# A change to a kernel

A Trainium2 kernel in raw Bass. Each change is traced through the code before it is run; then its result is given, and at the end why.

## The inputs

The reference program's inputs, by name, type and shape:

~~~text
L0_attn_x: float32 [2, 2048, 256]
L0_attn_means: float32 [8, 256]
L0_attn_prompt_weight: float32 [16, 256]
L0_attn_x_proj_weight: float32 [64, 256]
L0_attn_dt_projs_weight: float32 [256, 32]
L0_attn_dt_projs_bias: float32 [256]
L0_attn_A_logs: float32 [256, 16]
L0_attn_Ds: float32 [256]
L0_ffn_w_gate: float32 [256, 8]
L0_ffn_w1: float32 [8, 256, 512]
L0_ffn_w3: float32 [8, 256, 512]
L0_ffn_w2: float32 [8, 512, 256]
~~~

## The kernel

This version passes the check below. Parts that the changes do not touch are left out, as marked.

~~~python
from contextlib import ExitStack
import concourse.bass as bass
from concourse import mybir
F32 = mybir.dt.float32
U32 = mybir.dt.uint32
I32 = mybir.dt.int32
ALU = mybir.AluOpType
ACT = mybir.ActivationFunctionType
AX = mybir.AxisListType.X
P = 128
BATCH, LEN, D = 2, 2048, 256
TOK = BATCH * LEN
NT = TOK // P
KC = D // P
NB = 8
NS, DTR = 16, 32
NX = DTR + 2 * NS
E, H = 8, 512
HC = H // P
ROWW = D + 1
FT = (2 * TOK) // P + E - 1
FTP = FT + 1
CH = 512
NCH = TOK // CH
CPB = LEN // CH
TPC = CH // P
DG = 32
G = D // DG
NH = 4
RING = 4
SPI = G
SCAN_STEPS = (3, 4, 6, 7)
# ... lines 33 to 42 stand in the diff
    with ExitStack() as ctx:
        def sb(name, shape, dt=F32):
            return ctx.enter_context(nc.sbuf_tensor(name, shape, dt))
        def sem(name):
            return ctx.enter_context(nc.semaphore(name))
        def dram(name, shape):
            return nc.dram_tensor(name, shape, F32, kind="Internal").ap()
        xs_d = dram("xs_d", [TOK, D + 1])
# ... lines 51 to 57 stand in the diff
        dd = late[:, 0:2048].rearrange("p (s r c) -> p s r c", s=2, r=2)
        w1 = sb("w1", [P, E * KC * H])
        w3 = sb("w3", [P, E * KC * H])
        oh_b = [w3[:, h * GRP * 2 * FTP:(h + 1) * GRP * 2 * FTP].rearrange("p (t a j) -> p t a j", t=GRP, a=2)
                for h in range(HOT)]
        oh_a = [w3[:, 3456 + h * GRP * P:3456 + (h + 1) * GRP * P].rearrange("p (t j) -> p t j", t=GRP) for h in range(HOT)]
        spare = w3[:, 6528:7040]
# ... lines 65 to 72 left out
        w2x = sb("w2x", [P, NT * ROWW])
        w2 = w2x[:, 0:E * HC * D]
# ... lines 75 to 78 left out
        idb = sb("idb", [P, TPC], U32)
        ids = sb("ids", [P, NT], U32)
        state = sb("state", [P, G * NH])
        keep = sb("keep", [P, NCH + 1])
# ... lines 83 to 96 stand in the diff
        ye = pool[:, 2560:3072].rearrange("p (s c) -> p s c", s=2)
        flat = ring[:, :, :, :].rearrange("p a b c -> p (a b c)")
        def prep_buffers(v, el1, osort):
            return dict(xsr=v[:, 0:TPC * (D + 1)].rearrange("p (t c) -> p t c", c=D + 1),
                        xd=v[:, 2056:2056 + CH // 2], el=[v[:, 2568:3080], el1],
                        dd=[v[:, 3080 + 1024 * h:4104 + 1024 * h].rearrange("p (k c) -> p k c", k=2) for h in range(KC)],
                        osort=osort)
        osort = [sb("osort0", [NB, CH])[:, :], sb("osort1", [NB, CH])[:, :]]
        prep = [prep_buffers(pool, late[:, 3072:3584], osort[0]),
                prep_buffers(flat, flat[:, 5128:5640], osort[1])]
        ut = [v.rearrange("p (k c) -> p k c", k=KC) for v in (pool[:, 1032:2056], flat[:, 1032:2056], flat[:, 6144:7168])]
# ... lines 108 to 115 left out
        pos_a = sb("pos_a", [P, NT], U32)
        xin = ring[:, :, :, :].rearrange("p a b c -> p (a b c)").rearrange("p (t c) -> p t c", c=D)
        tmp = bc[:, :, :, :, :].rearrange("p a b c d -> p (a b c d)")
        room = [[tmp, 0, 2 * 2 * NH * CH], [late, 0, 4096]]
        def cut(n, parts=P):
            r = room[0] if room[0][1] + n <= room[0][2] else room[1]
            a = r[1]
            r[1] += n
            assert r[1] <= r[2]
            return r[0][0:parts, a:a + n]
# ... lines 126 to 132 stand in the diff
        lgT = cut(P)
        nat = cut(D * 3 + 64)
        stats = cut(2 * TPC * 6).rearrange("p (t c) -> p t c", c=6)
        mv = cut(2 * TPC * 2).rearrange("p (t c) -> p t c", c=2)
# ... lines 137 to 186 left out
        pd = fb[1]
        pt = ps("pt", 512)
        py = ps("py", 512)
        pz = py
        rows_ps = [(fa[0][:, :], fb[0][:, :]), (pb[:, 0:512], pb[:, 512:1024])]
# ... lines 192 to 210 stand in the diff
            eng.sem_inc(S["passed"], 1)
        def unit_index(chunk, g):
            return chunk * G + g
        def expert_turn(c, s):
            scans = len([m for m in SCAN_STEPS if m <= s])
            if isinstance(c, int) and c == 0:
                return s
            return c * (SPI + TPC) + (s + scans - TPC)
        REST_TURN = SPI * NCH + TPC * (NCH - 1)
# ... lines 220 to 226 left out
        def _(sp):
# ... lines 228 to 230 left out
            with sp.Fori(1, NCH // 2) as i:
                for h in range(2):
                    sp.wait_ge(x_sem[h], 16 * i)
                    apart(sp)
                    sp.dma_start(xin[:, bass.ds(8 * i + 4 * h, TPC), :],
# ... lines 236 to 242 stand in the diff
                sp.dma_start(acc_v[q], xin[:, TPC * q:TPC * q + TPC, :]).then_inc(S["acc_put"], 16)
            for e in range(E):
                load_up(e, w1, w1_in)
            sp.wait_ge(S["pad_ready"], 1)
            sp.dma_start(xn_d[TOK:TOK + P, :], pad).then_inc(S["xn_put"], 16)
            xn_v = xn_d[0:TOK, :].rearrange("(q j p) d -> q p j d", p=P, j=TPC)
            for q in range(NCH):
                sp.wait_ge(S[f"ln_rows{q % 2}"], TPC * (q // 2 + 1))
                sp.dma_start(xn_v[q], row[:, TPC * q:TPC * q + TPC, 0:D]).then_inc(S["xn_put"], 16)
            xs_v = xs_d.rearrange("(q j p) c -> q p j c", p=P, j=TPC)
            def load_sorted(c):
                sp.wait_ge(S[f"xs_put{c // CPB}"], 16 * NT // BATCH)
                if c >= 2:
# ... lines 256 to 264 stand in the diff
                    sp.dma_start(dd_d[D * c + P * h:D * c + P * h + P, :],
                                 prep[c % 2]["dd"][h].rearrange("p k c -> p (k c)")).then_inc(S[f"dd_put{c % 2}{h}"], 16)
            def store_bc(c):
                sp.wait_ge(S["pr_xd"], c + 1)
# ... lines 269 to 279 stand in the diff
                    apart(sp)
                    sp.wait_ge(S["du_put"], unit_index(c, g) - 1)
                apart(sp)
                for q in range(P // DG):
                    sp.dma_start(dd[DG * q:DG * q + DG, g % 2, :, :].rearrange("p k c -> p (k c)"),
                                 dd_d[bass.ds(unit_index(c, g) * DG, DG), :]).then_inc(dd_in[g % 2], 16)
            def load_bc(c, parity, quarters=range(P // DG)):
                for q in quarters:
                    for r in range(2):
                        n = r * NS + NH * q
                        src = bc_d[bass.ds(c, 1), n:n + NH, :].rearrange("o n c -> o (n c)").to_broadcast([DG, NH * CH])
                        sp.dma_start(bc[DG * q:DG * q + DG, parity, r, :, :] if isinstance(parity, int) else
                                     bc[DG * q:DG * q + DG, bass.ds(parity, 1), r, :, :], src).then_inc(S["bc_in"], 16)
            def load_down(e):
                sp.dma_start(w2[:, e * HC * D:(e + 1) * HC * D].rearrange("p (k d) -> p k d", k=HC),
                             w2_in[e].rearrange("(k p) d -> p k d", p=P)).then_inc(S["w2_in"], 16)
            load_sorted(0)
            sp.wait_ge(S["acc_put"], 16 * NCH)
            sp.wait_ge(S["ln_rows0"], NT // 2)
            sp.wait_ge(S["ln_rows1"], NT // 2)
            load_sorted(1)
# ... lines 301 to 327 stand in the diff
                    load_bc(0, 0, [c - 2])
                if c == 3:
                    for h in range(KC):
                        sp.wait_ge(S[f"dd_put0{h}"], 16)
                    load_dd(0, 0)
                    load_dd(0, 1)
            for n in range(KC * 2):
# ... lines 335 to 344 stand in the diff
                        load_dd(c, s)
                    if s == 3:
                        if not isinstance(c, int):
                            sp.wait_ge(S["hc_done"], G * c)
                            apart(sp)
                        sp.wait_ge(S["bc_in"], 128 * (c + 1))
# ... lines 351 to 375 stand in the diff
            po.memset(ident[:, :], 0.0).then_inc(S["pool_step"], 1)
            po.memset(fold[:, :], 0.0).then_inc(S["pool_step"], 1)
            po.memset(tri, 1.0).then_inc(S["pool_step"], 1)
            po.wait_ge(S["pool_step"], 3)
            po.affine_select(out=ident[:, :], in_=ident[:, :], compare_op=ALU.not_equal, fill=1.0, base=0,
                             pattern=[[-1, P]], channel_multiplier=1).then_inc(S["pool_const"], 1)
            for q in range(P // DG):
                po.affine_select(out=fold[:, :], in_=fold[:, :], compare_op=ALU.not_equal, fill=1.0, base=-DG * q,
                                 pattern=[[-1, DG]], channel_multiplier=1).then_inc(S["pool_step"], 1)
# ... lines 385 to 387 left out
            po.iota(row_u.bitcast(I32)[:, :, D:D + 1], [[P, NT], [0, 1]], base=0, channel_multiplier=1).then_inc(S["pool_const"], 1)
# ... lines 389 to 393 left out
            po.iota(c512, [[CH, NCH]], base=0, channel_multiplier=0, allow_small_or_imprecise_dtypes=True).then_inc(S["pool_const"], 1)
            po.iota(iota512[:, :], [[1, CH]], base=0, channel_multiplier=0, allow_small_or_imprecise_dtypes=True).then_inc(S["pool_const"], 1)
            def scatter(dst, index, t, done):
                po.indirect_dma_start(dst[:, :], bass.IndirectOffsetOnAxis(ap=index[:, t:t + 1], axis=0),
                                      row[:, t, 0:dst.shape[1]], None).then_inc(done, 16)
            for i in range(NCH // 2):
                po.wait_ge(S["ln_stats"], i + 1)
                for t in range(2 * TPC * i + TPC, 2 * TPC * (i + 1)):
                    po.tensor_scalar(row[:, t, 0:D], xin[:, t, :], mean[:, t:t + 1], rstd[:, t:t + 1], ALU.subtract,
                                     ALU.mult).then_inc(S["ln_rows1"], 1)
            po.wait_ge(S["ln_rows1"], NT // 2)
            po.wait_ge(S["pad_ready"], 1)
            po.dma_start(out[TOK:TOK + P, :], pad).then_inc(S["added"], 16)
            po.wait_ge(S["pos_ready"], 1)
            po.wait_ge(S["ln_rows0"], NT // 2)
# ... lines 409 to 411 left out
            def gather(j, slot):
                fixed = isinstance(j, int)
                po.wait_ge(meta_in[slot % 2], 16 * (j // 2 + 1) if fixed else 8 * j + (16 if slot % 2 == 0 else 8))
                if not fixed:
                    apart(po)
                if not fixed or j >= 4:
                    po.wait_ge(S["xtr_done"], j - 3)
                if not fixed:
                    apart(po)
                po.indirect_dma_start(xr[slot % 4], None, xn_d[:, :],
                                      bass.IndirectOffsetOnAxis(ap=meta.bitcast(U32)[:, slot, 0:1], axis=0)).then_inc(xr_in[slot % 4], 16)
            po.wait_ge(S["xn_put"], 16 * (NCH + 1))
            po.wait_ge(S["pr_tr"], NCH - 1)
            po.wait_ge(S["pr_ids"], NCH - 1)
            gather(0, 0)
            gather(1, 1)
            for h in range(KC):
                po.wait_ge(S[f"dd_put0{h}"], 16 * NCH // 2)
            gather(2, 2)
            gather(3, 3)
            def add_expert(turn, j, slot, parity):
# ... lines 433 to 437 left out
                po.indirect_dma_start(out[:, :], bass.IndirectOffsetOnAxis(ap=meta.bitcast(U32)[:, slot, 0:1], axis=0),
                                      ye[:, parity, :], None, compute_op=ALU.add).then_inc(S["added"], 16)
# ... lines 440 to 448 left out
            def turn(c):
                for s in range(SPI):
# ... lines 451 to 453 left out
                    po.wait_ge(S["h_ready"], unit_index(c, s) + 1)
                    if not isinstance(c, int):
                        apart(po)
                    for half in range(2):
# ... lines 458 to 461 left out
                        ins = po.tensor_tensor(r, r, c_rows, ALU.mult)
                    ins.then_inc(S["hc_done"], 1)
# ... lines 464 to 467 left out
            for i, (kind, n) in enumerate(REST_ADDS):
                if kind == "expert":
                    if n + 4 < FT:
                        gather(n + 4, (n + 4) % SPI)
                    add_expert(REST_TURN + i, n, n % SPI, n % 2)
# ... lines 473 to 476 left out
        def _(ac):
            for group, name in ((((mnat, means_in), (pnat, prompt_in), (xpnat, xproj_in),
                                  (dtnat, dtw_in.rearrange("(k p) r -> p k r", p=P)),
# ... lines 480 to 486 stand in the diff
                for dst, src in group:
                    ac.dma_start(dst, src).then_inc(S[name], 16)
            ac.wait_ge(S["const_in"], 16 * CONST_LOADS)
# ... lines 490 to 492 left out
            ac.copy(xprojT[:, :, :].rearrange("p k c -> p (k c)"), pt[:, 0:128]).then_inc(S["small_cp"], 1)
            ac.copy(wg[:, :, 0:NB], pt[:, 128:144].rearrange("p (k r) -> p k r", k=KC)).then_inc(S["small_cp"], 1)
            ac.copy(mT, pt[:, 144:160].rearrange("p (k r) -> p k r", k=KC)).then_inc(S["small_cp"], 1)
            ac.copy(pT, pt[:, 160:192].rearrange("p (k r) -> p k r", k=KC)).then_inc(S["small_cp"], 1)
            for at in (0, NX):
                ac.copy(dtwT[at:at + DTR, :], pt[at:at + DTR, 192:448]).then_inc(S["small_cp"], 1)
            ac.wait_ge(S["ln_mm"], 2)
            ac.wait_ge(S["dve_const"], 1)
            ac.copy(cpT[:, DTR + NS:NX], py[0:NB, 0:NS]).then_inc(S["cp_ready"], 1)
            def deviation(i):
                ac.wait_ge(S["ln_var"], i + 1)
                ac.activation(sd, rt, ACT.Sqrt).then_inc(S["ln_sd"], 1)
            deviation(0)
            for q in range(NCH):
# ... lines 507 to 509 left out
                for k, src in enumerate((fa[q % 2], fb[q % 2])):
                    ac.copy(xnT[:, q % 2, k, :], src[:, :]).then_inc(S["ln_ev"], 1)
# ... lines 512 to 514 left out
                ac.copy(lgT, pt[:, 0:P]).then_inc(S["ln_lgt"], 1)
            ac.wait_ge(S["sqrt_v"], 1)
            ac.activation(rn, var, ACT.Sqrt, scale=float(D)).then_inc(S["sqrt_done"], 1)
# ... lines 518 to 520 left out
            ac.wait_ge(S["const2_in"], 16 * CONST2_LOADS)
            ac.activation(aneg[:, :], aneg[:, :], ACT.Exp).then_inc(S["aneg_exp"], 1)
            def take_u(c):
                ac.wait_ge(S["pr_tr"], c + 1)
# ... lines 525 to 531 stand in the diff
                xd = prep[c % 2]["xd"]
                ac.wait_ge(S["pr_x"], c + 1)
                if c >= 2:
# ... lines 535 to 537 left out
                ac.copy(xd, x_ps[c % 2]).then_inc(S["pr_xd"], 1)
# ... lines 539 to 554 left out
            def exps(c, g):
                u = unit_index(c, g)
                ac.wait_ge(dd_in[g % 2], 64 * (c * (G // 2) + g // 2 + 1))
                if isinstance(c, int) and c == 0 and g == 0:
                    for h in range(KC):
                        ac.wait_ge(S[f"dd_put1{h}"], 16 * NCH // 2)
                    ac.wait_ge(S["pr_re"], KC * NCH)
                if not (isinstance(c, int) and c == 0 and g < RING):
                    ac.wait_ge(S["sum_done"], u - RING + 1)
                for n in range(NH):
                    ins = ac.activation(ring[:, g % RING, n, :], dd[:, g % 2, 0, :], ACT.Exp,
                                        scale=aneg[:, NH * g + n:NH * g + n + 1])
                ins.then_inc(S["exp_done"], 1)
            def put_du(c, g):
                if not (isinstance(c, int) and c == 0 and g == 0):
                    ac.wait_ge(S["dbu_done"], 2 * unit_index(c, g))
                ac.copy(pd[:, :], dd[:, g % 2, 1, :]).then_inc(S["du_put"], 1)
            def take_y(c, g, last=False):
                u = unit_index(c, g)
                ac.wait_ge(S["ytr_done"], u + 1)
                if not last:
                    ac.wait_ge(S["sum_done"], u + 2)
                if g == 0 and not (isinstance(c, int) and c == 0):
                    ac.wait_ge(S["yb_done"], c)
                ac.copy(ya[:, :, DG * g:DG * g + DG], pz[:, 384:512].rearrange("p (j d) -> p j d", j=TPC)).then_inc(S["ya_done"], 1)
            def hand_over(c):
                ac.wait_ge(S["ya_done"], G * (c + 1))
                ac.wait_ge(S["added"], landed(expert_turn(c, SCAN_STEPS[-1]) - 1))
                ac.copy(idb[:, :], ids[:, bass.ds(c * TPC, TPC)]).then_inc(S["idb_done"], 1)
                ac.wait_ge(S["idb_done"], c + 1)
                ac.copy(yb[:, :, :].rearrange("p t c -> p (t c)"), ya[:, :, :].rearrange("p t c -> p (t c)")).then_inc(S["yb_done"], 1)
            def take_sum(c, g):
                u = unit_index(c, g)
                ac.wait_ge(S["sum_done"], u + 1)
                if not (isinstance(c, int) and c == 0 and g == 0):
                    ac.wait_ge(S["ytr_done"], u)
                ac.copy(y1[:, :], pz[:, 256:384]).then_inc(S["y1_done"], 1)
            def weigh(g):
                ac.wait_ge(S["oh_b_done"], g + 1)
                for t in range(GRP):
                    at = GRP * g + t
# ... lines 596 to 607 stand in the diff
                softplus_abs(c)
                softplus_exp(c)
                if c + 1 < NCH:
                    take_x(c + 1)
                softplus_ln(c)
            ac.wait_ge(S["aneg_exp"], 2)
            def evac_xt(j, parity, bank=pt):
                ac.wait_ge(S["xtr_done"], j + 1)
                ac.copy(xt[:, parity, :], bank[:, 0:D]).then_inc(S["xt_done"], 1)
            def tanh(j, parity):
                ac.wait_ge(S["a_done"], j + 1)
                ac.activation(sg[:, parity, :], fa[parity][:, :], ACT.Tanh, scale=0.5).then_inc(S["tanh_done"], 1)
            def evac_ht(j):
                ac.wait_ge(S["htr_done"], j + 1)
                ac.copy(ht, pt[:, :]).then_inc(S["ht_done"], 1)
            def evac_y(j, parity, slot, turn):
                ac.wait_ge(S["w2_done"], j + 1)
                if turn is not None:
                    ac.wait_ge(S["added"], landed(turn))
                ac.activation(ye[:, parity, :], py[:, 0:D], ACT.Copy, scale=meta[:, slot, 1:2]).then_inc(S["ye_done"], 1)
# ... lines 628 to 631 left out
            def take_units(c, k):
# ... lines 633 to 639 left out
                elif not (isinstance(c, int) and c == 0):
                    take_sum(c - 1, k + G - 2)
            def turn(c):
                exps(c, 0)
                for s in range(SPI):
                    j = SPI * c + 1 + s
                    tanh(j, (s + 1) % 2)
                    put_du(c, s)
                    evac_ht(j - 1)
                    take_units(c, s)
                    ac.wait_ge(S["b_done"], j)
                    evac_xt(j + 1, s % 2)
                    if s + 1 < SPI:
                        exps(c, s + 1)
                    if s == 2 and not isinstance(c, int):
                        hand_over(c - 1)
                    evac_y(j - 1, s % 2, s, expert_turn(c, s - 2) if s >= 2 else
                           None if isinstance(c, int) else expert_turn(c - 1, SPI - 1) - (1 - s))
            for n in range(2):
                ac.wait_ge(S[f"bc_put{n}"], 32 * NCH // 2)
            turn(0)
            with ac.Fori(1, NCH) as c:
                turn(c)
            def turn_of(j):
                return REST_TURN + REST_ADDS.index(("expert", j)) if j >= SPI * NCH else expert_turn(NCH - 1, j - SPI * (NCH - 1))
            for j in REST:
                tanh(j, j % 2)
                evac_ht(j - 1)
                if j - REST[0] < 3:
                    take_units(NCH, j - REST[0])
                if j + 1 < FT:
                    ac.wait_ge(S["b_done"], j)
                    evac_xt(j + 1, (j + 1) % 2, pd if j - REST[0] >= 3 else pt)
                if j - REST[0] == 2:
                    hand_over(NCH - 1)
                evac_y(j - 1, (j - 1) % 2, (j - 1) % SPI, turn_of(j - 3))
            evac_ht(FT - 1)
            evac_y(FT - 1, (FT - 1) % 2, (FT - 1) % SPI, turn_of(FT - 3))
        @block.vector
        def _(ve):
            chained = [0]
            def link(ins, base=0):
                chained[0] += 1
                ins.then_inc(S["chain"], 1)
                ve.wait_ge(S["chain"], base + chained[0])
            ve.memset(wg[:, :, 2 * NB:DG], 0.0)
            ve.memset(pad, 0.0).then_inc(S["pad_ready"], 1)
# ... lines 687 to 691 left out
            ve.wait_ge(S["const_in"], 16 * CONST_LOADS)
            ve.tensor_tensor_reduce(mjunk, mnat, mnat, 1.0, 0.0, ALU.mult, ALU.add, msum).then_inc(S["norm_sq"], 1)
# ... lines 694 to 696 left out
            ve.tensor_scalar(mnrm, mnat, mrec, None, ALU.mult).then_inc(S["norm_ready"], 1)
            before_ln = chained[0]
            LN_LINKS = 7
            with ve.Fori(0, NCH // 2) as i:
                base = i * LN_LINKS
                q8 = 2 * TPC * i
                for h in range(2):
                    ve.wait_ge(x_sem[h], 16 * (i + 1))
                    for t in range(TPC * h, TPC * h + TPC):
                        ins = ve.bn_stats(stats[:, t, :], xin[:, bass.ds(q8 + t, 1), :].rearrange("p o d -> p (o d)"))
                link(ins, base)
                apart(ve)
                for t in range(2 * TPC):
                    ins = ve.bn_aggr(mv[:, t, :], stats[:, t, :])
# ... lines 711 to 713 left out
                ve.tensor_scalar(rt, mv[:, :, 1], EPS_LN, None, ALU.add).then_inc(S["ln_var"], 1)
                ve.wait_ge(S["ln_var"], i + 1)
                ve.wait_ge(S["ln_sd"], i + 1)
# ... lines 717 to 720 left out
                link(ve.tensor_tensor(rs, rs, sd, ALU.mult), base)
                ve.tensor_copy(rstd[:, bass.ds(q8, 2 * TPC)], rs).then_inc(S["ln_stats"], 1)
                for t in range(TPC):
                    ve.tensor_scalar(row[:, bass.ds(q8 + t, 1), 0:D].rearrange("p o d -> p (o d)"),
                                     xin[:, bass.ds(q8 + t, 1), :].rearrange("p o d -> p (o d)"),
                                     mv[:, t, 0:1], rs[:, t:t + 1], ALU.subtract, ALU.mult).then_inc(S["ln_rows0"], 1)
            assert chained[0] - before_ln == LN_LINKS
            chained[0] = before_ln + LN_LINKS * (NCH // 2)
            ve.wait_ge(S["ln_rows0"], NT // 2)
# ... lines 730 to 738 stand in the diff
            def over_t(v):
                return v.rearrange("p (o k) -> p o k", o=1).to_broadcast([P, NT, NB])
            def first_largest(src, top, onehot):
                link(ve.tensor_reduce(top, src, AX, ALU.max))
                link(ve.tensor_tensor(eq, src, over_k(top), ALU.is_equal))
                link(ve.tensor_tensor(eq, eq, over_t(km8), ALU.mult))
# ... lines 745 to 783 left out
            ve.tensor_tensor(prf[:, 1, :], pr, mx, ALU.mult).then_inc(S["probs_ready"], 1)
# ... lines 785 to 823 left out
            ve.tensor_scalar(aneg[:, :], aneg[:, :], -1.0, None, ALU.mult).then_inc(S["aneg_exp"], 1)
            def one_hots(g):
                at = GRP * g % NT
# ... lines 827 to 833 left out
                ve.tensor_tensor(oh_b[g % HOT][:, :, 0, :], oh_b[g % HOT][:, :, 1, :],
                                 idp1[:, at:at + GRP].rearrange("p (t o) -> p t o", o=1).to_broadcast(shape),
                                 ALU.mult).then_inc(S["oh_b_done"], 1)
# ... lines 837 to 844 left out
                ve.tensor_copy(tab[:, :, 1], inv[:, 1, :]).then_inc(S["tab_ready"], 1)
# ... lines 846 to 906 left out
            def silu(j, parity):
# ... lines 908 to 912 left out
                ve.scalar_tensor_tensor(s, s, 0.5, fb[0][:, :], ALU.mult, ALU.mult).then_inc(S["silu_done"], 1)
            silu(0, 0)
            def turn(c):
                ve.wait_ge(S["bc_in"], 128 * (c + 1))
# ... lines 917 to 925 left out
        def _(pe):
            pe.wait_ge(S["const_in"], 16 * CONST_LOADS)
            pe.wait_ge(S["pool_const"], 1)
            pe.wait_ge(S["norm_ready"], 1)
            for k in range(KC):
# ... lines 931 to 935 left out
                for at in (0, NX):
                    ins = pe.matmul(pt[at:at + DTR, 192 + P * k:192 + P * k + P], dtnat[:, k, :], ident[:, :], start=True,
                                    stop=True, tile_position=(0, at))
            ins.then_inc(S["small_tr"], 1)
            pe.wait_ge(S["small_cp"], 6)
            for k in range(KC):
                ins = pe.matmul(py[0:NB, 0:NS], mT[:, k, :], pT[:, k, :], start=(k == 0), stop=(k == KC - 1))
            ins.then_inc(S["ln_mm"], 2)
            pe.wait_ge(S["cp_ready"], 1)
            def turn_tokens(q):
# ... lines 946 to 948 left out
                for t in range(TPC):
                    pe.wait_ge(S[f"ln_rows{h}"], TPC * (q // 2) + t + 1)
                    for k, dst in enumerate((fa[h], fb[h])):
                        ins = pe.transpose(dst[:, P * t:P * t + P], row[:, TPC * q + t, P * k:P * k + P], ident[:, :])
                ins.then_inc(S["ln_tr"], 1)
# ... lines 954 to 957 left out
            for q in range(NCH):
# ... lines 959 to 963 left out
                for k in range(KC):
                    for t in range(TPC):
                        ins = pe.matmul(pt[DG * t:DG * t + DG, 0:P], wg[:, k, :], xnT[:, q % 2, k, P * t:P * t + P],
                                        start=(k == 0), stop=(k == KC - 1), tile_position=(0, DG * t))
                ins.then_inc(S["ln_mm"], 1)
# ... lines 969 to 976 left out
            def turn_rows(c):
# ... lines 978 to 982 left out
                else:
                    pe.wait_ge(S["pr_ut"], KC * (c - 1))
                for t in range(TPC):
                    for k in range(KC):
                        ins = pe.transpose(rows_ps[c % 2][k][:, P * t:P * t + P], prep[c % 2]["xsr"][:, t, P * k:P * k + P],
                                           ident[:, :])
                ins.then_inc(S["pr_tr"], 1)
            def project(c):
                buf = prep[c % 2]
                pe.wait_ge(S["pr_ut"], KC * (c + 1))
# ... lines 993 to 996 left out
                for k in range(KC + 1):
                    lhs, rhs = (xprojT[:, k, :], ut[c % 3][:, k, :]) if k < KC else (cpT[:, :], buf["osort"])
                    for to, tokens in halves:
                        ins = pe.matmul(x_ps[c % 2][to, :], lhs, rhs[:, tokens], start=(k == 0), stop=(k == KC),
                                        tile_position=(0, to.start))
                ins.then_inc(S["pr_x"], 1)
            def project_delta(c):
                pe.wait_ge(S["pr_xd"], c + 1)
                for turn, done in ((0, "pr_dh"), (1, "pr_dp")):
                    for h in range(KC):
                        n = (h + turn) % 2
                        at = NX * n
                        if turn == 0 and c:
                            pe.wait_ge(S["pr_re"], KC * (c - 1) + h + 1)
                        if turn == 1:
                            pe.wait_ge(S[f"pr_dh{h}"], c + 1)
                        pe.matmul(delta_ps[h][:, CH // 2 * n:CH // 2 * n + CH // 2], dtwT[at:at + DTR, P * h:P * h + P],
                                  prep[c % 2]["xd"][at:at + DTR, :], start=True, stop=True,
# ... lines 1015 to 1031 stand in the diff
                pe.wait_ge(S["y1_done"], u + 1)
                if not (isinstance(c, int) and c == 0 and g == 0):
                    pe.wait_ge(S["ya_done"], u)
                pe.transpose(pz[:, 384:512], y1[:, :], ident[:, :]).then_inc(S["ytr_done"], 1)
            def invert(g):
                pe.wait_ge(S["oh_a_done"], g + 1)
                pe.wait_ge(S["oh_p_done"], g + 1)
                for t in range(GRP):
                    ins = pe.matmul(py[:, 0:2 * FTP], oh_a[g % HOT][:, t, :], oh_b[g % HOT][:, t, :, :].rearrange("p a j -> p (a j)"),
                                    start=(g == 0 and t == 0), stop=(g == NGRP - 1 and t == GRP - 1))
                ins.then_inc(S["inv_step"], 1)
# ... lines 1043 to 1046 left out
            for c in range(NCH):
                project(c)
                if c == 0:
                    invert(NGRP - 1)
# ... lines 1051 to 1053 left out
            def turn_x(slot, landed, bank=pt):
                pe.wait_ge(xr_in[slot], landed)
                for k in range(KC):
                    ins = pe.transpose(bank[:, P * k:P * k + P], xr[slot][:, P * k:P * k + P], ident[:, :])
                ins.then_inc(S["xtr_done"], 1)
# ... lines 1059 to 1069 stand in the diff
                    ins.then_inc(done, 1)
            def turn_h(j, parity):
                pe.wait_ge(S["silu_done"], j + 1)
# ... lines 1073 to 1089 stand in the diff
            def fold_units(c, k):
                if k >= 3:
                    turn_y(c, k - 3)
                elif not (isinstance(c, int) and c == 0):
                    turn_y(c - 1, k + G - 3)
                if k >= 2:
                    if not (isinstance(c, int) and c == NCH):
                        fold_states(c, k - 2)
                elif not (isinstance(c, int) and c == 0):
                    fold_states(c - 1, k + G - 2)
            def units_read(c, k):
                first = isinstance(c, int) and c == 0
                if not (first and k < 3):
                    pe.wait_ge(S["ya_done"], G * c + k - 2)
                if not (first and k < 2):
                    pe.wait_ge(S["y1_done"], min(G * NCH, G * c + k - 1) if isinstance(c, int) else G * c + k - 1)
            def turn(c):
                e_down, e_up = expert_of(SPI * c), expert_of(SPI * c + 1)
                for s in range(SPI):
                    j = SPI * c + 1 + s
                    up(j, (s + 1) % 2, e_up)
                    e_next = expert_of(j + 1) if s + 1 < SPI else None
# ... lines 1112 to 1125 stand in the diff
            for j in REST:
                up(j, j % 2, e_up)
                e_next = expert_of(j + 1) if j + 1 < FT else None
                turn_h(j - 1, (j - 1) % 2)
# ... lines 1130 to 1135 stand in the diff
                        pe.wait_ge(S["ya_done"], G * NCH)
                    else:
                        pe.wait_ge(S["ht_done"], j)
                    turn_x((j + 1) % 4, 16 * ((j + 1) // 4 + 1), pd if after_scan else pt)
                if j - REST[0] < 3:
                    units_read(NCH, j - REST[0])
                down(j - 1, e_down)
                e_down, e_up = e_up, e_next
# ... lines 1144 to 1149 stand in the diff
_OUTS = [((TOK + P, D), "float32")]
def kernel(**inputs):
    import numpy as _np
    import concourse.bacc as _bacc
    from concourse import mybir as _mybir
# ... lines 1155 to 1168 left out
~~~

## The check

Each version is built for the chip and then run in the instruction-level simulator with its race detector on. The run must end, and the outputs must be finite and agree with the reference within bounds. A version can fail by a data race, a semaphore race, a deadlock, NaN or inf, wrong values, a read of memory that it has not written, or a refusal by the build. The simulator fills memory that was never written with NaN and refuses most reads of bytes that still belong to an earlier tile.

## Change 1, to the kernel above

~~~diff
--- before.py
+++ after.py
@@ -33,10 +33,11 @@
 REST_SCAN_STEPS = (1, 2, 3, 4)
 assert len(SCAN_STEPS) == TPC and SCAN_STEPS[-1] == SPI - 1
 REST = range(SPI * NCH + 1, FT)
-CONST_LOADS, CONST2_LOADS = 5, 6 + G
+CONST_LOADS, CONST2_LOADS = 5, 8
 GRP = 8
 NGRP = 2 * NT // GRP
 HOT = 3
+EARLY = 2
 EPS_LN, EPS_NORM = 1e-5, 1e-12
 BIG = 3.0e38
 def program(nc, x_in, means_in, prompt_in, xproj_in, dtw_in, dtb_in, alog_in, ds_in, gate_in, w1_in, w3_in, w2_in, out):
@@ -51,7 +52,6 @@
         xn_d = dram("xn_d", [TOK + P, D])
         bc_d = dram("bc_d", [NCH, 2 * NS, CH])
         dd_d = dram("dd_d", [NCH * D, 2 * CH])
-        u_d = dram("u_d", [NCH * D, CH])
         ring = sb("ring", [P, RING, NH, CH])
         bc = sb("bc", [P, 2, 2, NH, CH])
         late = sb("late", [P, 2 * 2 * CH + 2 * TPC * D])
@@ -83,14 +83,14 @@
         aneg = sb("aneg", [P, G * NH])
         ident = sb("ident", [P, P])
         fold = sb("fold", [P, DG])
-        skip = sb("skip", [DG, D])
+        skip = sb("skip", [P, D])
+        dcol = sb("dcol", [P, KC])
         y1 = sb("y1", [P, P])
         meta = sb("meta", [P, SPI, 2])
         tab = sb("tab", [P, FTP, 2])
         etab = sb("etab", [1, FTP], I32)
         pool = sb("pool", [P, 5128])
         xr = [pool[:, at:at + D] for at in (0, 256, 3072, 3328)]
-        ug = pool[0:DG, 3584:4608].rearrange("p (s c) -> p s c", s=2)
         xt = pool[:, 512:1024].rearrange("p (s c) -> p s c", s=2)
         sg = pool[:, 1024:2048].rearrange("p (s c) -> p s c", s=2)
         ht = pool[:, 2048:2560]
@@ -126,7 +126,6 @@
         xnT = cut(2 * KC * CH).rearrange("p (s k c) -> p s k c", s=2, k=KC)
         lg = cut(NT * 16).rearrange("p (t c) -> p t c", c=16)
         pad = cut(D)
-        dcol = cut(G, DG)
         ones = cut(2 * NB * NT)
         tri = cut(P)
         wg = cut(KC * DG).rearrange("p (k c) -> p k c", k=KC)
@@ -192,19 +191,18 @@
         x_ps = [fa[1][:, 0:CH // 2], fa[1][:, CH // 2:CH]]
         inv = py[:, 0:2 * FTP].rearrange("p (a j) -> p a j", a=2)
         delta_ps = [fb[1], pt]
-        names = """passed x_in0 x_in1 const_in const2_in pad_ready xn_put w13_in w2_in ln_stats ln_var ln_sd ln_rows0 ln_rows1
+        names = """passed x_in0 x_in1 const_in const2_in pad_ready xn_put w1_in w3_in w2_in ln_stats ln_var ln_sd ln_rows0 ln_rows1
         ln_tr ln_ev ln_mm ln_lgt ln_back skip_ready acc_put pool_const dve_const small_tr small_cp cp_ready norm_sq
         norm_sqrt norm_ready sqrt_v sqrt_done chain masks_ready ranks_ready gap_ready exp_gap probs_ready pos_ready
         ffn_pos_ready pool_step xs_put0 xs_put1 oh_a_done oh_e_done oh_b_done oh_p_done inv_step tab_ready aneg_exp xs_in0 xs_in1 pr_tr pr_ut pr_os pr_x
         pr_xd pr_dp0 pr_dp1 pr_dh0 pr_dh1 pr_ab pr_ex pr_ln pr_de pr_du bc_put0 bc_put1 dd_put00 dd_put01 dd_put10
-        dd_put11 u_put0 u_put1 u_put2 ug_in0 ug_in1 pr_ids pr_re bc_in dd_in0 dd_in1 exp_done du_put dbu_done scan_done h_ready hc_done sum_done y1_done
+        dd_put11 pr_ids pr_re bc_in dd_in0 dd_in1 exp_done du_put dbu_done scan_done h_ready hc_done sum_done y1_done
         ytr_done ya_done yb_done idb_done meta_in0 meta_in1 xr_in0 xr_in1 xr_in2 xr_in3 xtr_done xt_done a_done b_done tanh_done s1_done silu_done
         htr_done ht_done w2_done ye_done added""".split()
         S = {n: sem(n) for n in names}
         x_sem = [S["x_in0"], S["x_in1"]]
         dd_in = [S["dd_in0"], S["dd_in1"]]
         xr_in = [S[f"xr_in{k}"] for k in range(4)]
-        ug_in = [S["ug_in0"], S["ug_in1"]]
         meta_in = [S["meta_in0"], S["meta_in1"]]
         block = ctx.enter_context(nc.Block())
         def apart(eng):
@@ -236,7 +234,7 @@
                                  x_v[bass.ds(2 * i + h, 1), :, :, :].rearrange("o p j d -> (o p) j d")).then_inc(x_sem[h], 16)
             def load_up(e, w, src):
                 sp.dma_start(w[:, e * KC * H:(e + 1) * KC * H].rearrange("p (k h) -> p k h", k=KC),
-                             src[e].rearrange("(k p) h -> p k h", p=P)).then_inc(S["w13_in"], 16)
+                             src[e].rearrange("(k p) h -> p k h", p=P)).then_inc(S["w1_in" if w is w1 else "w3_in"], 16)
             acc_v = out[0:TOK, :].rearrange("(q j p) d -> q p j d", p=P, j=TPC)
             for q in range(NCH):
                 sp.wait_ge(x_sem[q % 2], 16 * (q // 2 + 1))
@@ -256,9 +254,6 @@
                     sp.wait_ge(S["pr_tr"], c - 1)
                     sp.wait_ge(S["pr_ids"], c - 1)
                 sp.dma_start(prep[c % 2]["xsr"], xs_v[c]).then_inc(S[f"xs_in{c % 2}"], 16)
-            def store_u(c):
-                sp.wait_ge(S["pr_ut"], KC * (c + 1))
-                sp.dma_start(u_d[D * c:D * c + D, :].rearrange("(k p) t -> p k t", p=P), ut[c % 3]).then_inc(S[f"u_put{c % 3}"], 16)
             def store_dd(c):
                 for h in range(KC):
                     sp.wait_ge(S["pr_du"], KC * c + h + 1)
@@ -269,11 +264,6 @@
                 for n in range(2):
                     sp.dma_start(bc_d[c][:, CH // 2 * n:CH // 2 * n + CH // 2],
                                  prep[c % 2]["xd"][NX * n + DTR:NX * n + NX, :]).then_inc(S[f"bc_put{c % 2}"], 16)
-            def load_u(c, g):
-                if not (isinstance(c, int) and c == 0 and g < 2):
-                    sp.wait_ge(S["sum_done"], unit_index(c, g) - 1)
-                    apart(sp)
-                sp.dma_start(ug[:, g % 2, :], u_d[bass.ds(unit_index(c, g) * DG, DG), :]).then_inc(ug_in[g % 2], 16)
             def load_dd(c, g):
                 if not (isinstance(c, int) and c == 0 and g < 2):
                     sp.wait_ge(S["exp_done"], unit_index(c, g) - 1)
@@ -301,27 +291,26 @@
             def load_meta(j, slot, parity):
                 sp.dma_start(meta[:, slot, :], tab[:, bass.ds(j, 1), :].rearrange("p o c -> p (o c)")).then_inc(meta_in[parity], 16)
             load_sorted(2)
-            store_u(0)
             store_bc(0)
             for c in range(NCH):
                 if c + 3 < NCH:
                     load_sorted(c + 3)
                 if c + 1 < NCH:
-                    store_u(c + 1)
                     store_bc(c + 1)
                 store_dd(c)
-                if c == 0:
+                if c == NCH // 2 - 1:
+                    sp.wait_ge(S["tab_ready"], 1)
+                    for j in range(4):
+                        if j >= 2:
+                            sp.wait_ge(meta_in[j % 2], 16)
+                        load_meta(j, j, j % 2)
                     for h in range(2):
                         sp.wait_ge(S[f"xs_put{h}"], 16 * NT // BATCH)
                     sp.wait_ge(S["xn_put"], 16 * (NCH + 1))
                     sp.wait_ge(S["inv_step"], NGRP)
-                    sp.wait_ge(S["tab_ready"], 1)
-                    for j in range(5):
-                        if j >= 2:
-                            sp.wait_ge(meta_in[j % 2], 16 * (j // 2))
-                        load_meta(j, j, j % 2)
-                load_down(c)
-                load_up(c, w3, w3_in)
+                if NCH // 2 <= c < NCH // 2 + EARLY:
+                    load_up(c - NCH // 2, w3, w3_in)
+                    load_down(c - NCH // 2)
                 if c == 2:
                     sp.wait_ge(S["bc_put0"], 32)
                 if 2 <= c < 2 + P // DG:
@@ -335,10 +324,6 @@
                 sp.wait_ge(S[f"dd_put{n // 2}{n % 2}"], 16 * NCH // 2)
             for n in range(2):
                 sp.wait_ge(S[f"bc_put{n}"], 32 * NCH // 2)
-            for n in range(3):
-                sp.wait_ge(S[f"u_put{n}"], 16 * ((NCH - 1 - n) // 3 + 1))
-            load_u(0, 0)
-            load_u(0, 1)
             def turn(c):
                 for s in range(SPI):
                     if not (isinstance(c, int) and s < 2):
@@ -351,25 +336,26 @@
                         if not isinstance(c, int):
                             apart(sp)
                     j = SPI * c + 1 + s
-                    sp.wait_ge(S["xtr_done"], j + 2)
+                    sp.wait_ge(S["xtr_done"], j + 1)
                     if not isinstance(c, int):
                         apart(sp)
-                    sp.wait_ge(meta_in[(s + 1) % 2], 16 * (SPI // 2 * c + (s + 3) // 2 + 1))
+                    sp.wait_ge(meta_in[s % 2], 16 * (SPI // 2 * c + (s + 2) // 2 + 1))
                     if not isinstance(c, int):
                         apart(sp)
-                    load_meta(j + 4, (s + 5) % SPI, (s + 1) % 2)
-                    if not (isinstance(c, int) and s < 2):
-                        load_u(c, s)
+                    load_meta(j + 3, (s + 4) % SPI, s % 2)
                     if 3 <= s < 3 + P // DG:
                         load_bc((c + 1) % NCH, (c + 1) % 2, [s - 3])
+                    if isinstance(c, int) and s + EARLY < E:
+                        load_up(s + EARLY, w3, w3_in)
+                        load_down(s + EARLY)
             turn(0)
             with sp.Fori(1, NCH) as c:
                 turn(c)
             for j in REST:
-                if j + 4 < FT:
-                    sp.wait_ge(S["xtr_done"], j + 2)
-                    sp.wait_ge(meta_in[j % 2], 16 * ((j + 2) // 2 + 1))
-                    load_meta(j + 4, (j + 4) % SPI, j % 2)
+                if j + 3 < FT:
+                    sp.wait_ge(S["xtr_done"], j + 1)
+                    sp.wait_ge(meta_in[(j + 3) % 2], 16 * ((j + 1) // 2 + 1))
+                    load_meta(j + 3, (j + 3) % SPI, (j + 3) % 2)
             sp.wait_ge(S["bc_in"], 128 * (NCH + 1))
         @block.gpsimd
         def _(po):
@@ -480,7 +466,7 @@
                                   (wg[:, :, NB:2 * NB], gate_in.rearrange("(k p) e -> p k e", p=P))), "const_in"),
                                 ((*((dtb[:, k:k + 1], dtb_in[P * k:P * k + P].rearrange("(p o) -> p o", o=1))
                                     for k in range(KC)),
-                                  *((dcol[:, g:g + 1], ds_in[DG * g:DG * g + DG].rearrange("(p o) -> p o", o=1)) for g in range(G)),
+                                  *((dcol[:, k:k + 1], ds_in[P * k:P * k + P].rearrange("(p o) -> p o", o=1)) for k in range(KC)),
                                   *((aneg[DG * q:DG * q + DG, :].rearrange("p (g n) -> p g n", g=G),
                                      alog_in.rearrange("(g d) (q n) -> q d g n", d=DG, n=NH)[q])
                                     for q in range(P // DG))), "const2_in")):
@@ -525,7 +511,6 @@
                 if c >= 3:
                     ac.wait_ge(S["pr_x"], c - 2)
                     ac.wait_ge(S["pr_du"], KC * (c - 2))
-                    ac.wait_ge(S[f"u_put{c % 3}"], 16 * (c // 3))
                 for k in range(KC):
                     ac.copy(ut[c % 3][:, k, :], rows_ps[c % 2][k]).then_inc(S["pr_ut"], 1)
             def take_x(c):
@@ -596,12 +581,11 @@
                     ins = ac.activation(oh_b[g % HOT][:, t, 1, :], oh_b[g % HOT][:, t, 1, :], ACT.Copy,
                                         scale=prf[:, at // NT, at % NT:at % NT + 1])
                 ins.then_inc(S["oh_p_done"], 1)
-            for g in range(NGRP - 2):
+            for g in range(NGRP - 1):
                 weigh(g)
             take_u(0)
-            weigh(NGRP - 2)
+            weigh(NGRP - 1)
             take_x(0)
-            weigh(NGRP - 1)
             for c in range(NCH):
                 if c + 1 < NCH:
                     take_u(c + 1)
@@ -730,9 +714,8 @@
             ve.engine_nop().then_inc(S["sqrt_v"], 1)
             ve.wait_ge(S["const2_in"], 16 * CONST2_LOADS)
             ve.wait_ge(S["pool_const"], 1)
-            ve.tensor_tensor(skip[:, :].rearrange("p (g d) -> p g d", g=G),
-                             ident[0:DG, 0:DG].rearrange("p (o d) -> p o d", o=1).to_broadcast([DG, G, DG]),
-                             dcol.rearrange("p (g o) -> p g o", o=1).to_broadcast([DG, G, DG]), ALU.mult).then_inc(S["skip_ready"], 1)
+            for k in range(KC):
+                ve.tensor_scalar(skip[:, P * k:P * k + P], ident[:, :], dcol[:, k:k + 1], None, ALU.mult).then_inc(S["skip_ready"], 1)
             ve.wait_ge(S["ln_rows1"], NT // 2)
             def over_k(v):
                 return v.rearrange("p (t o) -> p t o", o=1).to_broadcast([P, NT, NB])
@@ -1015,17 +998,13 @@
                                   tile_position=(at, 0)).then_inc(S[f"{done}{h}"], 1)
             def fold_states(c, g):
                 u = unit_index(c, g)
-                pe.wait_ge(ug_in[g % 2], 16 * (c * (G // 2) + g // 2 + 1))
                 pe.wait_ge(S["hc_done"], u + 1)
                 if not (isinstance(c, int) and c == 0 and g == 0):
                     pe.wait_ge(S["y1_done"], u)
                 for n in range(NH):
                     for q in range(TPC):
-                        pe.matmul(pz[DG * q:DG * q + DG, 256:384], fold[:, :], ring[:, g % RING, n, P * q:P * q + P],
-                                  start=(n == 0), stop=False, tile_position=(0, DG * q))
-                for q in range(TPC):
-                    ins = pe.matmul(pz[DG * q:DG * q + DG, 256:384], skip[:, DG * g:DG * g + DG], ug[:, g % 2, P * q:P * q + P],
-                                    start=False, stop=True, tile_position=(0, DG * q))
+                        ins = pe.matmul(pz[DG * q:DG * q + DG, 256:384], fold[:, :], ring[:, g % RING, n, P * q:P * q + P],
+                                        start=(n == 0), stop=(n == NH - 1), tile_position=(0, DG * q))
                 ins.then_inc(S["sum_done"], 1)
             def turn_y(c, g):
                 u = unit_index(c, g)
@@ -1059,11 +1038,17 @@
             def expert_of(j):
                 apart(pe)
                 return pe.value_load(etab[0:1, bass.ds(j, 1)], min_val=0, max_val=E - 1)
+            def expert_landed(name, j, e):
+                if isinstance(j, int) and j <= SPI:
+                    pe.wait_ge(S[name], e * 16 + 16)
+                    apart(pe)
             def up(j, parity, e):
                 pe.wait_ge(S["xt_done"], j + 1)
                 for w, dst, done in ((w1, fa[parity], S["a_done"]), (w3, fb[0], S["b_done"])):
-                    if w is w3 and not (isinstance(j, int) and j == 0):
-                        pe.wait_ge(S["silu_done"], j)
+                    if w is w3:
+                        expert_landed("w3_in", j, e)
+                        if not (isinstance(j, int) and j == 0):
+                            pe.wait_ge(S["silu_done"], j)
                     for k in range(KC):
                         ins = pe.matmul(dst[:, :], xt[:, parity, P * k:P * k + P],
                                         w[:, bass.ds(e * (KC * H) + H * k, H)], start=(k == 0), stop=(k == KC - 1))
@@ -1073,17 +1058,22 @@
                 for k in range(HC):
                     ins = pe.transpose(pt[:, P * k:P * k + P], sg[:, parity, P * k:P * k + P], ident[:, :])
                 ins.then_inc(S["htr_done"], 1)
+            def skip_rows(parity):
+                for k in range(KC):
+                    pe.matmul(py[:, P * k:P * k + P], xt[:, parity, P * k:P * k + P], skip[:, P * k:P * k + P], start=(k == 0),
+                              stop=False)
             def down(j, e):
+                expert_landed("w2_in", j, e)
                 pe.wait_ge(S["ht_done"], j + 1)
                 for k in range(HC):
                     ins = pe.matmul(py[:, 0:D], ht[:, P * k:P * k + P],
-                                    w2[:, bass.ds(e * (HC * D) + D * k, D)], start=(k == 0), stop=(k == HC - 1))
+                                    w2[:, bass.ds(e * (HC * D) + D * k, D)], start=False, stop=(k == HC - 1))
                 ins.then_inc(S["w2_done"], 1)
             pe.wait_ge(S["pr_de"], KC * NCH)
             pe.wait_ge(S["pr_xd"], NCH)
-            pe.wait_ge(S["w13_in"], 16 * 2 * E)
+            pe.wait_ge(S["w1_in"], 16 * E)
+            pe.wait_ge(S["skip_ready"], KC)
             pe.wait_ge(S["tab_ready"], 1)
-            pe.wait_ge(S["skip_ready"], 1)
             turn_x(0, 16)
             up(0, 0, expert_of(0))
             turn_x(1, 16)
@@ -1112,14 +1102,15 @@
                     turn_h(j - 1, s % 2)
                     pe.wait_ge(S["ye_done"], j)
                     fold_units(c, s)
+                    skip_rows(s % 2)
                     pe.wait_ge(S["ht_done"], j)
                     turn_x((s + 2) % 4, 16 * (SPI // 4 * c + (s + 2) // 4 + 1))
                     units_read(c, s)
-                    if isinstance(c, int) and s == 0:
-                        pe.wait_ge(S["w2_in"], 16 * E)
                     down(j - 1, e_down)
                     e_down, e_up = e_up, e_next
             turn(0)
+            pe.wait_ge(S["w3_in"], 16 * E)
+            pe.wait_ge(S["w2_in"], 16 * E)
             with pe.Fori(1, NCH) as c:
                 turn(c)
             e_down, e_up = expert_of(REST[0] - 1), expert_of(REST[0])
@@ -1130,6 +1121,7 @@
                 pe.wait_ge(S["ye_done"], j)
                 if j - REST[0] < 3:
                     fold_units(NCH, j - REST[0])
+                skip_rows((j - 1) % 2)
                 if j + 1 < FT:
                     after_scan = j - REST[0] >= 3
                     if after_scan:
@@ -1144,6 +1136,7 @@
             pe.wait_ge(S["ht_done"], FT - 1)
             turn_h(FT - 1, (FT - 1) % 2)
             pe.wait_ge(S["ye_done"], FT)
+            skip_rows((FT - 1) % 2)
             down(FT - 1, e_down)
 _INS = ["L0_attn_x", "L0_attn_means", "L0_attn_prompt_weight", "L0_attn_x_proj_weight", "L0_attn_dt_projs_weight",
         "L0_attn_dt_projs_bias", "L0_attn_A_logs", "L0_attn_Ds", "L0_ffn_w_gate", "L0_ffn_w1", "L0_ffn_w3", "L0_ffn_w2"]
~~~

### Trace

1. Hunks in order.
 - CONST2_LOADS becomes 8, and EARLY = 2 is new.
 - `u_d` goes.
 - `skip` becomes [P, D], `dcol` becomes its own [P, KC] buffer, and `ug` goes. The `cut` for `dcol` goes.
 - `w13_in` splits into `w1_in` and `w3_in`. The `u_put*` and `ug_in*` semaphores go.
 - `load_up` picks its semaphore by `w`. `store_u` and `load_u` go.
 - SP loads metas 0 to 3 at c == 3, and w3/w2 of experts 0 and 1 at c = 4, 5. Experts 2 to 7 are loaded inside `turn(0)`. Meta prefetch goes from j+4 to j+3.
 - ACT loads `dcol` in 2 pieces, `take_u` loses its `u_put` wait, and the `weigh` order shifts.
 - VectorE builds two diagonal blocks of `skip`.
 - PE: `fold_states` loses the skip matmul. `expert_landed` and `skip_rows` are new. `down` uses start=False. The full w3/w2 waits move to after `turn(0)`.

2. Constants. The const2 group holds KC = 2 `dtb` pieces, 2 `dcol` pieces and 4 `aneg` pieces, so 8 agrees. `skip_ready` rises by one per k, and PE waits for KC = 2. `skip[:, P*k:P*k+P]` is `ident` scaled by a [P,1] column, both in SBUF from partition 0, which is legal. Per-partition SBUF growth is 8 bytes for `dcol`, since the old `skip` already had 256 columns.

3. Algebra. `xt[:, parity, P*k:...]` is [d in chunk k, token], and `skip` is diag(D). Their product is D·xn for the tile's tokens, then scaled by `meta[:, slot, 1:2]`. Each token appears in two expert tiles. The printed `prf[:, 1, :]` is `pr * mx`; the first weight's lines are left out. Weights summing to one would preserve the skip term, but the rest of that computation is not printed.

4. Accumulate bits. `skip_rows` has start at k=0, which clears the whole bank's bits. Columns 128 to 255 then have clear bits and are overwritten at k=1. `down` with start=False adds on columns 0 to 255. Does a `fold_states` start intervene? PE order is `fold_units`, `skip_rows`, `turn_x`, `units_read` (waits only), `down`. `turn_x` writes `pt` or `pd`. No start hits `py` in between, so the sums stand.

5. `xt` lifetime. In step s, tile j-1 sits in parity s%2, and ACT's `evac_xt(j + 1, s % 2)` overwrites that. It waits `xtr_done` ≥ j+2, raised by the `turn_x` queued after `skip_rows`. The Trainium skill (TensorE page) states that MATMULs start and complete in program order, so the read is finished. Closed.

6. Metas. At c=0, s=0: j=1, wait `xtr_done` ≥ 2, `meta_in[0]` ≥ 32 (metas 0 and 2), load meta 4 into slot 4. At s=1: `meta_in[1]` ≥ 32 (metas 1 and 3), load meta 5. At s=2: `meta_in[0]` ≥ 48, load meta 6. A middle trip, c=3, s=4: j=29, `meta_in[0]` ≥ 16·(12+3+1) = 256, meaning metas 0 to 30 even, and meta 32 goes to slot 0. In REST, the first j = 65 loads meta 68 after `meta_in[0]` ≥ 16·34, which is metas 0 to 66 even. Meta J is still loaded at `xtr_done` ≥ J-2, as before. Only one DMA is ever in flight per meta semaphore.

7. `expert_landed`. The lines are `pe.wait_ge(S[name], e * 16 + 16)`, for j ≤ 8, against increments from `load_up(c - NCH // 2, w3, w3_in)` at c=4 and c=5. Tile 0 of expert 0 waits `w3_in` ≥ 16. Is load 0 complete before load 1 begins? After load 0 at c=4, SP issues `load_down(0)`, one quarter of `load_bc`, and at c=5 `load_sorted` is skipped because c+3 = 8. Then come `store_bc(6)` (waits `pr_xd`) and `store_dd(5)` (waits `pr_du`), and then load 1. None of these waits on `w3_in`, and no compute engine signals that load 0 landed. So both loads can be in flight on one semaphore.

8. Consequence. The DMA page of the Trainium skill says a DMA's 16 increments come from engines that finish independently, and that with two DMAs in flight on one semaphore a wait for the first can be filled by the second's early completions. Thus `w3_in` = 16 can be, say, 10 from load 0 and 6 from load 1. `up(0)` would then read w3 of expert 0 before it has landed. Do PE's later waits mend this? Before `up(0)` come `pr_de`, `pr_xd`, `w1_in` ≥ 128, `skip_ready`, `tab_ready` and `turn_x(0)`'s `xr_in`. None depends on load 0's completion. The full `w3_in` ≥ 128 wait stands only after `turn(0)`.

9. The same holds for `w2_in`: `down(0)` waits 16 while `load_down(0)` and `load_down(1)` share it, and `load_down(2)` joins once SP passes `xtr_done` ≥ 2. For e = 1 the threshold 32 can likewise be met with expert 2's increments. By contrast, the printed meta code inserts `sp.wait_ge(meta_in[j % 2], 16)` before each reuse, and s == 3 waits `bc_in` before the next `load_bc`. Those keep intermediate thresholds unambiguous; the w3/w2 loads have no counterpart.

10. Possible hang in `expert_landed`. Expert e ≥ 2 is loaded at SP step s = e-2, which needs `xtr_done` ≥ s+2. A tile 1 of expert 7 would block PE before `turn_x(6)`. With 8192 assignments spread over 8 experts, the early tiles are expected to be experts 0 and 1, though that depends on the data. Only a skewed input makes this bite.

11. `skip_rows` and the `py` bank. `pz = py`, 512 fp32, one bank. ACT reads `pz[:, 256:384]` in `take_sum` and `pz[:, 384:512]` in `take_y`. `units_read` waits `y1_done` and `ya_done`, and still precedes `down`. But `skip_rows(s % 2)` comes before it, directly after `fold_units`. At c=0, s=2: `fold_states(0, 0)` raises `sum_done` to 1 and ACT may start `take_sum(0, 0)`. PE goes on to `skip_rows(0)`, writing `py[:, 0:256]` on all quadrants. `y1_done` ≥ 1 is awaited only in `units_read(0, 2)`, later. The PSUM page makes a TensorE write beside a ScalarE read of one bank and quadrant a collision, disjoint columns included. Finding: an unordered bank conflict, repeated in each step that folds.

12. Remaining places. `take_u` drops the `u_put` wait along with the store that read `ut`; its waits on `pr_x` and `pr_du` cover the remaining printed readers. The delayed w3 and w2 loads still come after `inv_step`, `xs_put` and `xn_put`, as before, for the reuse of the one-hot and row regions. Users of `spare` are not printed.

13. Weighing. Two faults stand: the ambiguous thresholds on `w3_in`/`w2_in` (steps 7 to 9) and the `py` bank conflict (step 11). Both lack ordering on every schedule. The first is met at `up(0)`, before `turn(0)`; the second needs step s=2 of `turn(0)`. The forecast is that a semaphore race should be reported first, with the bank conflict as the next most probable outcome.

Verdict before the run: it fails with a semaphore race (chance of passing: 4 in 100).

### Result

The version failed with a data race.

~~~text
PsumBankConflict: PSUM bank conflict (core 0): Activation READ(py) and the earlier PE WRITE(py) both use PSUM bank 7, partitions 0-31, and nothing orders them: the earlier instruction is PE instruction #428 and engine Activation is only synchronized with PE instructions through #426.
Prior Instruction I-4171 :  PE Matmult out=[dt.float32@py_set+128:[[512, 128], [1, 128]]] in=[dt.float32@skip_set+128:[[256, 128], [1, 128]], dt.float32@pool_set+640:[[5128, 128], [1, 128]]] start_tensor_calc=False stop_tensor_calc=False tile_size=(128, 128) tile_position=(0, 0) 
Current Instruction I-1786 : ACT TensorCopy wait:S[sum_done]>=1 out=[dt.float32@y1_set:[[128, 128], [1, 128]]] in=[dt.float32@py_set+256:[[512, 128], [1, 128]]]  update:S[y1_done]++1
~~~

## Trying a fix

Step 11 found it: PE #428 is `skip_rows` writing `py`, bank 7, beside I-1786; Activation knows PE only through #426. `units_read` must precede `skip_rows`, which must stay before `turn_x` for `xt`; REST likewise. Steps 7 to 9 also need each w3/w2 load to await its predecessor.

~~~diff
--- before.py
+++ after.py
@@ -234,4 +234,6 @@
                                  x_v[bass.ds(2 * i + h, 1), :, :, :].rearrange("o p j d -> (o p) j d")).then_inc(x_sem[h], 16)
             def load_up(e, w, src):
+                if w is w3 and e > 0:
+                    sp.wait_ge(S["w3_in"], 16 * e)
                 sp.dma_start(w[:, e * KC * H:(e + 1) * KC * H].rearrange("p (k h) -> p k h", k=KC),
                              src[e].rearrange("(k p) h -> p k h", p=P)).then_inc(S["w1_in" if w is w1 else "w3_in"], 16)
@@ -282,4 +284,6 @@
                                      bc[DG * q:DG * q + DG, bass.ds(parity, 1), r, :, :], src).then_inc(S["bc_in"], 16)
             def load_down(e):
+                if e > 0:
+                    sp.wait_ge(S["w2_in"], 16 * e)
                 sp.dma_start(w2[:, e * HC * D:(e + 1) * HC * D].rearrange("p (k d) -> p k d", k=HC),
                              w2_in[e].rearrange("(k p) d -> p k d", p=P)).then_inc(S["w2_in"], 16)
@@ -1103,8 +1107,8 @@
                     pe.wait_ge(S["ye_done"], j)
                     fold_units(c, s)
+                    units_read(c, s)
                     skip_rows(s % 2)
                     pe.wait_ge(S["ht_done"], j)
                     turn_x((s + 2) % 4, 16 * (SPI // 4 * c + (s + 2) // 4 + 1))
-                    units_read(c, s)
                     down(j - 1, e_down)
                     e_down, e_up = e_up, e_next
@@ -1122,4 +1126,5 @@
                 if j - REST[0] < 3:
                     fold_units(NCH, j - REST[0])
+                    units_read(NCH, j - REST[0])
                 skip_rows((j - 1) % 2)
                 if j + 1 < FT:
@@ -1130,6 +1135,4 @@
                         pe.wait_ge(S["ht_done"], j)
                     turn_x((j + 1) % 4, 16 * ((j + 1) // 4 + 1), pd if after_scan else pt)
-                if j - REST[0] < 3:
-                    units_read(NCH, j - REST[0])
                 down(j - 1, e_down)
                 e_down, e_up = e_up, e_next
~~~

`y1_done` and `ya_done` now cover both ACT readers before PE writes `py` again. ACT's `take_units` precedes its wait for the new `xtr_done`, so the earlier wait should close no cycle. `skip_rows` still precedes `turn_x`, which protects `xt`, and no start comes between it and `down`. SP's added waits depend only on its own earlier loads. Left-out lines, the weights' sum and a hidden second fault remain the risks. Chance of passing: 77 in 100.

The patched version passed the check.

The run confirms that `units_read` before `skip_rows` passes the check and meets no hang; the patched version was not run on a chip. The reordering cures the fault. It gives up overlap: `turn_x` now follows ACT's reads. That steps 7 to 9 "also need each w3/w2 load to await its predecessor" is unproven, and the SP waits end overlap between two w3 loads or two w2 loads. The possible hang of step 10 remains in `expert_landed`.

## Why change 1 failed

The rule comes from the Trainium skill's PSUM page: TensorE writing and ScalarE reading one bank and quadrant at once collide, even at disjoint columns. Before the change, `units_read` stood ahead of `down`, the only expert matmuls into `py`, so ACT's reads of `pz` came first. A chip would be exposed too: per that page, an overlap raises `PSUM_COLLISION`, and colliding readers mostly get wrong data.

The trace in hindsight. Step 13 went wrong. Step 11 had the exact pair and step, yet step 13 put "the ambiguous thresholds on `w3_in`/`w2_in`" first because `up(0)` runs earlier. It assumed, unchecked, that the checker reports such thresholds. The failing run had issued `up(0)` and `down(0)` on PE before the reported matmul, and the message names no semaphore race. The patched version adds waits between the loads, so its pass does not show whether they were needed.

Step 8 also overclaimed in "None depends on load 0's completion". `store_dd(5)` is issued between `load_up(0, ...)` and `load_up(1, ...)`, and the DMA page says a semaphore increment lands only after every earlier write from that engine. A wait on that store's full count could therefore imply that load 0 landed; whether PE's waits before `up(0)` reach one depends on lines left out.

Step 9 missed the same rule. SP waits for the full `dd_put` counts before `turn(0)`, and `store_dd(6)` and `store_dd(7)` are issued after the loads of experts 0 and 1, so by that rule those loads have landed before expert 2's are issued. Also, `turn_x(2, ...)`, which PE runs before `down(0)`, needs `gather(2, 2)`, which is queued after the waits on `dd_put0`. "Both lack ordering on every schedule" holds for the bank pair but was not shown for the loads. The page's warning about two DMAs on one semaphore still stands; on a chip this was not run.

To carry over. When a matmul is moved ahead of a wait, list every read or write by another engine in the PSUM bank and quadrants it writes, not only in its columns, and check that each is still ordered with it, here by a wait that precedes the matmul in PE order.
